# A change to a kernel

A Trainium2 kernel in raw Bass. Each change is traced through the code before it is run; then its result is given, and at the end why.

## The inputs

From the reference program:

~~~python
kernel_name = 'mk_early_fusion_embed_d1_tok_img768_r4_4d7ee8'
~~~

The reference program's inputs, by name, type and shape:

~~~text
x: float32 [16, 3, 224, 224]
x_txt: int32 [16, 512]
L0_tok_W: float32 [768, 192]
L0_tok_b: float32 [192]
L0_tok_cls: float32 [1, 192]
L0_tok_pos_embed: float32 [1, 197, 192]
L0_txt_basin_coords: float32 [32000, 64]
L0_txt_proj_w: float32 [192, 64]
L0_txt_norm_w: float32 [192]
L0_attn_w_key: float32 [512, 192]
L0_attn_w_value: float32 [512, 192]
L0_attn_w_query: float32 [512, 192]
L0_attn_w_gate: float32 [8, 192]
L0_attn_w_out: float32 [192, 512]
L0_ffn_router_w: float32 [192, 8]
L0_ffn_w_gate: float32 [8, 192, 192]
L0_ffn_w_up: float32 [8, 192, 192]
L0_ffn_w_down: float32 [8, 192, 192]
L0_ffn_ws_gate: float32 [192, 768]
L0_ffn_ws_up: float32 [192, 768]
L0_ffn_ws_down: float32 [768, 192]
L0_ffn_sg_w: float32 [192, 1]
L0_ffn_sg_b: float32 [1]
~~~

## The kernel

This version passes the check below. Parts that the changes do not touch are left out, as marked.

~~~python
import concourse.bass as bass
from concourse import mybir
from contextlib import ExitStack
F32 = mybir.dt.float32
F32R = mybir.dt.float32r
BF16 = mybir.dt.bfloat16
I32 = mybir.dt.int32
U32 = mybir.dt.uint32
ACT = mybir.ActivationFunctionType
ALU = mybir.AluOpType
AX = mybir.AxisListType
P = 128
B, T, D = 16, 709, 192
# ... lines 14 to 17 left out
STEP = 16
NCH = -(-T // STEP)
TPAD = NCH * STEP
# ... lines 21 to 27 left out
DECAY, WRITE = 0.95, 0.1
# ... lines 29 to 31 left out
        last = nc.tensor.matmul(out, lhsT, rhs, start=start and n == 0, stop=stop and n == len(pairs) - 1)
    return last
def pipeline(eng, n, ring, stages, peel=1, turn=None):
    for s in range(ring * peel):
        for lag, body in stages:
            if s >= lag:
                body(s - lag, (s - lag) % ring, (s - lag) // ring)
    with eng.Fori(peel, n // ring) as i:
        if turn:
            turn(i)
        for u in range(ring):
            for lag, body in stages:
                body(ring * i + u - lag, (u - lag) % ring, i + (u - lag) // ring)
    for s in range(n, n + max(lag for lag, _ in stages)):
        for lag, body in stages:
            if s - lag < n:
                body(s - lag, (s - lag) % ring, (s - lag) // ring)
# ... lines 49 to 52 left out
def prepare(nc, I, scratch, W, C):
# ... lines 54 to 56 left out
    with ctx:
# ... lines 58 to 61 left out
        def sem(name):
            sems.append(nc.alloc_semaphore(name))
            return sems[-1]
# ... lines 65 to 164 left out
        def _(sp):
# ... lines 166 to 190 left out
            pipeline(sp, B, 2, [(0, images)])
# ... lines 192 to 197 left out
        def _(pool):
# ... lines 199 to 232 left out
            pipeline(pool, B, 2, [(3, rms_inverse), (0, gather)], peel=2)
        @block.scalar
        def _(act):
# ... lines 236 to 249 left out
            def lead(n):
                hi, cols = pieces[n][1][0], pieces[n][2]
                act.wait_ge(s_raw[n % 2], raw_count[n + 1][n % 2])
                nc.scalar.activation(hi[:, cols], raw[n % 2][:, 0:cols.stop - cols.start], ACT.Copy).then_inc(s_hi, 1)
# ... lines 254 to 256 left out
            def leads(c, b, r):
                if isinstance(c, int) and 2 * c < len(pieces) - 1:
                    lead(2 * c)
                    lead(2 * c + 1)
            def basin_columns(c, b, r):
                act.wait_ge(s_bT, done2(c))
                act.wait_ge(s_emb, free2(c))
                nc.scalar.activation(basinT[b][:, :, :], ps_tT[b][:, 0:2 * P].rearrange("p (j n) -> p j n", j=2), ACT.Copy).then_inc(s_bTc, 1)
# ... lines 265 to 279 left out
            pipeline(act, B, 2, [(4, store_text), (1, basin_columns), (1, store_patches), (2, squares), (0, leads)], peel=2)
            lead(len(pieces) - 1)
        @block.vector
        def _(dve):
# ... lines 284 to 320 left out
            def rests(c, b, r):
                if isinstance(c, int) and 2 * c < len(pieces) - 1:
# ... lines 323 to 341 left out
            pipeline(dve, B, 2, [(3, stage_text), (0, stage_patches), (0, rests), (2, mean_square)], peel=2)
            rest(len(pieces) - 1)
        @block.tensor
        def _(pe):
# ... lines 346 to 382 left out
            pipeline(pe, B, 2, [(1, basin_transposes), (0, patches), (2, embed)])
    nc.clear_and_free_semaphores(sems)
    nc.all_engine_barrier()
def attention_tables(nc, I, scratch, C):
# ... lines 387 to 394 left out
    with ctx:
# ... lines 396 to 399 left out
        def sem(name):
            sems.append(nc.alloc_semaphore(name))
            return sems[-1]
# ... lines 403 to 449 left out
        def _(sp):
# ... lines 451 to 467 left out
            sp.dma_start(dst[DA:D, c0:NCH, :], kqT_b[DB:P, 0:TPAD - c0 * STEP, :].rearrange("d (c s) h -> d c (s h)", s=STEP)).then_inc(s_tab, 16)
# ... lines 469 to 475 left out
        def _(act):
            act.wait_ge(s_wTp, 1)
            for n, wT in enumerate((wkT[0], wkT[1], wvT[0], wvT[1])):
                r = DA if n % 2 == 0 else DB
                nc.scalar.activation(wT[:, :, :], ps[n][0:r, :].rearrange("p (m n) -> p m n", m=4), ACT.Copy).then_inc(s_wT, 1)
            for n in range(2):
                nc.scalar.activation(woT[:, 2 * n:2 * n + 2, :], ps[4 + n][:, 0:2 * D].rearrange("p (m n) -> p m n", m=2), ACT.Copy).then_inc(s_wT, 1)
            nc.scalar.activation(wgT[0][:, :], ps[6][0:DA, 0:NH], ACT.Copy).then_inc(s_wT, 1)
            nc.scalar.activation(wgT[1][:, :], ps[6][0:DB, NH:2 * NH], ACT.Copy).then_inc(s_wT, 1)
# ... lines 485 to 488 left out
            for m in range(4):
                for t in range(2):
                    for n, (a, b) in enumerate(SPLIT):
# ... lines 492 to 494 left out
                        nc.scalar.activation(kvT[:, t, a:b], ps[2 * t + n][:, 0:b - a], ACT.Copy).then_inc(s_kvc, 1)
                for h in (2 * m, 2 * m + 1):
                    for j in range(0, PER, 2):
                        bank = ps[4 + (PER * h + j) % 4]
                        act.wait_ge(s_bank, PER * h + j + 1)
                        if j < 4:
                            a, b = SPLIT[j // 2]
                            nc.scalar.activation(kqT_a[:, a:b, h], bank[:, 0:b - a], ACT.Copy).then_inc(s_evA, 1)
                        else:
# ... lines 504 to 506 left out
                            nc.scalar.activation(rows[0:n, k, 0:D], bank[0:n, 0:D], ACT.Copy)
                            nc.scalar.activation(rows[0:n, k, D:2 * D], bank[0:n, D:2 * D], ACT.Copy, scale=gscale[0:n, k, h:h + 1]).then_inc(s_evA, 1)
# ... lines 509 to 566 left out
                for k, n in enumerate(BLK):
                    bank, c = ps[2 * half + k // 4], k % 4 * P
                    last = nc.tensor.transpose(bank[0:b - a, c:c + n], h0[0:n, k, a:b], ident[0:n, 0:n])
            last.then_inc(s_x0Tp, 1)
            pe.wait_ge(s_x0T, 1)
            for k, n in enumerate(BLK):
                last = mm(nc, ps[4][0:n, k * NH:(k + 1) * NH], [(x0T[q][:, k * P:k * P + n], wgT[q][:, :]) for q in range(2)])
            last.then_inc(s_gl, 1)
            pe.wait_ge(s_gt, 2)
            for m in range(4):
                for t, wT in enumerate((wkT, wvT)):
                    for n, (a, b) in enumerate(SPLIT):
                        if m:
                            pe.wait_ge(s_kvc, 4 * m - 3 + 2 * t + n)
                        mm(nc, ps[2 * t + n][:, 0:b - a], [(wT[q][:, m, :], x0T[q][:, a:b]) for q in range(2)]).then_inc(s_kv, 1)
                pe.wait_ge(s_kvc, 4 * m + 4)
                for h in (2 * m, 2 * m + 1):
                    r = slice(h % 2 * DK, (h % 2 + 1) * DK)
                    for j in range(PER):
                        n = PER * h + j
                        bank = ps[4 + n % 4]
                        if n >= 4:
                            pe.wait_ge(s_evA if j % 2 == 0 else s_evD, (n - 4) // 2 + 1)
                        if j < 4:
                            a, b = SPLIT[j // 2]
                            if j % 2 == 0:
                                out, wcols = bank[:, 0:b - a], slice(0, DA)
                            else:
                                out, wcols = bank[DB * (j // 2):DB * (j // 2) + DB, 0:b - a], slice(DA, D)
                            last = nc.tensor.matmul(out, wq[r, m, wcols], kvT[r, 0, a:b], start=True, stop=True)
                        else:
                            k, s = j - 4, BLK[j - 4]
                            nc.tensor.matmul(bank[0:s, 0:D], kvT[r, 0, k * P:k * P + s], wq[r, m, :], start=True, stop=True)
                            last = nc.tensor.matmul(bank[0:s, D:2 * D], kvT[r, 1, k * P:k * P + s], woT[r, m, :], start=True, stop=True)
                        last.then_inc(s_bank, 1)
    nc.clear_and_free_semaphores(sems)
    nc.all_engine_barrier()
RING = 3
def done(c):
    return c + 1 + RING
def free(c):
    return c + 1
def tokens(nc, I, scratch, C, W):
    ctx = ExitStack()
    sems = []
    with ctx:
        def sb(name, shape, dt=F32):
            return ctx.enter_context(nc.sbuf_tensor(name, shape, dt))
        def ring(name, shape, dt=F32):
            return [sb(f"{name}_{n}", shape, dt) for n in range(RING)]
        def pb(name, shape, dt=F32):
            return ctx.enter_context(nc.psum_tensor(name, shape, dt))
        def sem(name):
            sems.append(nc.alloc_semaphore(name))
            return sems[-1]
        h = ring("h", [P, 2, D])
        x1 = ring("x1", [P, 2, D])
# ... lines 624 to 629 stand in the diff
        rs1 = ring("rs1", [P, 2])
        st2 = ring("st2", [P, 2, 6])
        mv2 = ring("mv2", [P, 2, 2])
        ve2 = ring("ve2", [P, 2])
        rs2 = ring("rs2", [P, 2])
        x1a = ring("x1a", [DA, 2 * P])
        x1b = ring("x1b", [DB, 2 * P])
        x2a = ring("x2a", [DA, 2 * P])
        x2b = ring("x2b", [DB, 2 * P])
        kqa = ring("kqa", [DA, P])
        kqb = ring("kqb", [DB, P])
        kqvo = ring("kqvo", [P, 2 * D])
        sc = ring("sc", [P, 2 * P])
        Ma = ring("Ma", [DA, D])
        Mb = ring("Mb", [DB, D])
        Msa = ring("Msa", [DA, D])
        Msb = ring("Msb", [DB, D])
        lg = ring("lg", [P, 2, NE + 1])
        mx = ring("mx", [P, 2, 8])
        ix = ring("ix", [P, 2, 8], U32)
        ixf = ring("ixf", [P, 2, 2])
        oh = ring("oh", [P, 4, NE])
        ohs = ring("ohs", [P, 2, NE], BF16)
        ld = ring("ld", [P, NE], BF16)
        pb8 = ring("pb8", [P, 2, NE])
        prod = ring("prod", [P, 4, NE])
        slf = ring("slf", [P, 4])
        slu = ring("slu", [P, 4], U32)
        ps_x1, ps_sc, ps_o, ps_m, ps_x2, ps_lg, ps_pos = [pb(n, [P, 512]) for n in
                                                          ("ps_x1", "ps_sc", "ps_o", "ps_m", "ps_x2", "ps_lg", "ps_pos")]
        s_h_in = [sem(f"h_in{n}") for n in range(RING)]
        s_k_in = [sem(f"k_in{n}") for n in range(RING)]
        s_h2_out = [sem(f"h2_out{n}") for n in range(RING)]
        s_x2T_out = [sem(f"x2T_out{n}") for n in range(RING)]
        s_scat = [sem(f"scattered{n}") for n in range(RING)]
        s_init = sem("init")
        s_apart_dve, s_apart_pool = sem("apart_dve"), sem("apart_pool")
        s_st1, s_ag1, s_ve1, s_rs1 = sem("stats1"), sem("aggr1"), sem("var1"), sem("rstd1")
        s_x1, s_hx = sem("x1"), sem("hx")
        s_x1Tp, s_x1T = sem("x1T_product"), sem("x1T")
        s_scp, s_sc = sem("score_product"), sem("scores")
        s_om, s_mp = sem("attention_product"), sem("write_product")
# ... lines 672 to 678 stand in the diff
        s_oh, s_ohs = sem("onehot"), sem("onehot_sum")
        s_ld = sem("load_done")
        s_posp, s_pb8, s_prod, s_slf, s_slot = sem("pos_product"), sem("pos_base"), sem("pos_chosen"), sem("slot_float"), sem("slot")
        block = ctx.enter_context(nc.Block())
        ident = C["ident"]
        c16 = DECAY ** STEP
        hb = scratch["hbuf"]
        def at(dram, c):
            return dram[bass.ds(c, 1)].rearrange("c a b -> (c a) b")
        @block.sync
        def _(sp):
            def loads(c, b, r):
                sp.wait_ge(s_hx, free(c))
                src = hb[bass.ds(c * STEP, STEP), :, :].rearrange("t (k a) d -> (t k) (a d)", a=2)
                sp.dma_start(h[b][:, :, :].rearrange("p a d -> p (a d)"), src).then_inc(s_h_in[b], 16)
            def tables(c, b, r):
                sp.wait_ge(s_om, free(c))
                sp.dma_start(kqa[b][:, :], at(scratch["kqT"], c)[0:DA, :]).then_inc(s_k_in[b], 16)
                sp.dma_start(kqb[b][:, :], at(scratch["kqT"], c)[DA:D, :]).then_inc(s_k_in[b], 16)
                src = scratch["kqvo"][bass.ds(c * STEP, STEP), :, :].rearrange("s h d -> (s h) d")
                sp.dma_start(kqvo[b][:, :], src).then_inc(s_k_in[b], 16)
            def stores(c, b, r):
                sp.wait_ge(s_h2, done(c))
                sp.dma_start(at(scratch["h2"], c), h2[b][:, :, :].rearrange("p a d -> p (a d)")).then_inc(s_h2_out[b], 16)
                sp.wait_ge(s_x2T, done(c))
                sp.dma_start(at(scratch["x2T"], c)[0:DA, :], x2a[b][:, :]).then_inc(s_x2T_out[b], 16)
                sp.dma_start(at(scratch["x2T"], c)[DA:D, :], x2b[b][:, :]).then_inc(s_x2T_out[b], 16)
            for b in range(RING):
                sp.sem_inc(s_h2_out[b], 16)
                sp.sem_inc(s_x2T_out[b], 32)
            pipeline(sp, NCH, RING, [(0, loads), (6, stores), (1, tables)], peel=2)
            for b in range(RING):
                sp.wait_ge(s_h2_out[b], 16 * (NCH // RING) + 16)
                sp.wait_ge(s_x2T_out[b], 32 * (NCH // RING) + 32)
        @block.gpsimd
        def _(pool):
            for s in (s_rs1, s_rs2):
                pool.sem_inc(s, RING)
            pool.wait_ge(s_init, 1)
            def norm1(c, b, r):
                pool.wait_ge(s_ve1, done(c))
                nc.gpsimd.tensor_tensor(rs1[b][:, :], ve1[b][:, :], C["neghalf"][:, 0:2], ALU.pow).then_inc(s_rs1, 1)
            def norm2(c, b, r):
                pool.wait_ge(s_ve2, done(c))
# ... lines 723 to 738 stand in the diff
                act.wait_ge(s_M, done(c - 1))
                nc.scalar.activation(Msa[b][:, :], Ma[b][:, :], ACT.Copy, scale=c16)
                nc.scalar.activation(Msb[b][:, :], Mb[b][:, :], ACT.Copy, scale=c16).then_inc(s_Ms, 1)
            def x2_columns(c, b, r):
                act.wait_ge(s_x2Tp, done(c))
# ... lines 744 to 755 stand in the diff
            nc.vector.memset(Mb[0][:, :], 0.0)
            nc.vector.memset(ld[0][:, :], 0.0).then_inc(s_init, 1)
            dve.wait_ge(s_init, 1)
            for s in (s_st1, s_ag1, s_ve1, s_x1, s_hx, s_sc, s_M, s_h2, s_st2, s_ag2, s_ve2, s_x2, s_lg, s_mx, s_ix,
                      s_ixf, s_oh, s_ohs, s_ld, s_pb8, s_prod, s_slf, s_slot):
                dve.sem_inc(s, RING)
            def stats1(c, b, r):
                dve.wait_ge(s_h_in[b], 16 * r + 16)
                nc.vector.bn_stats(st1[b][:, 0, :], h[b][:, 0, :])
                nc.vector.bn_stats(st1[b][:, 1, :], h[b][:, 1, :]).then_inc(s_st1, 1)
                dve.wait_ge(s_st1, done(c))
                dve.sem_inc(s_apart_dve, 1)
                nc.vector.bn_aggr(mv1[b][:, 0, :], st1[b][:, 0, :])
                nc.vector.bn_aggr(mv1[b][:, 1, :], st1[b][:, 1, :]).then_inc(s_ag1, 1)
                dve.wait_ge(s_ag1, done(c))
                nc.vector.tensor_scalar(ve1[b][:, :], mv1[b][:, :, 1], LN_EPS, None, ALU.add).then_inc(s_ve1, 1)
            def normed1(c, b, r):
                dve.wait_ge(s_rs1, done(c))
                for half in range(2):
                    last = nc.vector.tensor_scalar(x1[b][:, half, :], h[b][:, half, :], mv1[b][:, half, 0:1],
                                                   rs1[b][:, half:half + 1], ALU.subtract, ALU.mult)
                last.then_inc(s_x1, 1)
                dve.wait_ge(s_x1, done(c))
                nc.vector.tensor_tensor(hx[b][:, :, :], h[b][:, :, :], x1[b][:, :, :], ALU.add).then_inc(s_hx, 1)
            def masked(c, b, r):
                dve.wait_ge(s_scp, done(c))
                nc.vector.tensor_tensor(sc[b][:, :], ps_sc[:, 0:2 * P], C["maskf"][:, :, :, :].rearrange("p a s b -> p (a s b)"),
                                        ALU.mult).then_inc(s_sc, 1)
            def state(c, b, r):
                dve.wait_ge(s_mp, done(c))
                dve.wait_ge(s_Ms, done(c))
                dve.wait_ge(s_om, done(c - 2))
                n = (b + 1) % RING
                nc.vector.scalar_tensor_tensor(out=Ma[n][:, :], in0=ps_m[:, 0:D], scalar=c16, in1=Msa[b][:, :],
                                               op0=ALU.mult, op1=ALU.add)
                nc.vector.scalar_tensor_tensor(out=Mb[n][:, :], in0=ps_m[0:DB, D:2 * D], scalar=c16, in1=Msb[b][:, :],
                                               op0=ALU.mult, op1=ALU.add).then_inc(s_M, 1)
            def residual(c, b, r):
                dve.wait_ge(s_om, done(c))
                dve.wait_ge(s_h2_out[b], 16 * r + 16)
                nc.vector.scalar_tensor_tensor(out=h2[b][:, :, :], in0=ps_o[:, 0:2 * D].rearrange("p (a d) -> p a d", a=2),
                                               scalar=C["decay"][:, 0:1], in1=hx[b][:, :, :],
                                               op0=ALU.mult, op1=ALU.add).then_inc(s_h2, 1)
                dve.wait_ge(s_h2, done(c))
                nc.vector.bn_stats(st2[b][:, 0, :], h2[b][:, 0, :])
                nc.vector.bn_stats(st2[b][:, 1, :], h2[b][:, 1, :]).then_inc(s_st2, 1)
                dve.wait_ge(s_st2, done(c))
                dve.sem_inc(s_apart_dve, 1)
                nc.vector.bn_aggr(mv2[b][:, 0, :], st2[b][:, 0, :])
                nc.vector.bn_aggr(mv2[b][:, 1, :], st2[b][:, 1, :]).then_inc(s_ag2, 1)
                dve.wait_ge(s_ag2, done(c))
                nc.vector.tensor_scalar(ve2[b][:, :], mv2[b][:, :, 1], LN_EPS, None, ALU.add).then_inc(s_ve2, 1)
            def choose(c, b, r):
                dve.wait_ge(s_lgp, done(c))
                nc.vector.tensor_copy(lg[b][:, :, :], ps_lg[:, 0:2 * (NE + 1)].rearrange("p (a e) -> p a e", a=2)).then_inc(s_lg, 1)
                dve.wait_ge(s_lg, done(c))
                dve.sem_inc(s_apart_dve, 1)
                nc.vector.max(mx[b][:, 0, :], lg[b][:, 0, 0:NE])
                nc.vector.max(mx[b][:, 1, :], lg[b][:, 1, 0:NE]).then_inc(s_mx, 1)
                dve.wait_ge(s_mx, done(c))
                dve.sem_inc(s_apart_dve, 1)
                nc.vector.max_index(ix[b][:, 0, :], mx[b][:, 0, :], lg[b][:, 0, 0:NE])
                nc.vector.max_index(ix[b][:, 1, :], mx[b][:, 1, :], lg[b][:, 1, 0:NE]).then_inc(s_ix, 1)
                nc.vector.tensor_tensor(C["pre"][:, bass.ds(2 * c, 2), 0:1], mx[b][:, :, 0:1], mx[b][:, :, 1:2], ALU.subtract)
                nc.vector.tensor_scalar(C["pre"][:, bass.ds(2 * c, 2), 1:2], lg[b][:, :, NE:NE + 1], C["sgb"][:, 0:1], None, ALU.add)
                dve.wait_ge(s_ix, done(c))
                nc.vector.tensor_copy(ixf[b][:, :, :], ix[b][:, :, 0:2]).then_inc(s_ixf, 1)
                dve.wait_ge(s_ixf, done(c))
                nc.vector.tensor_tensor(oh[b][:, :, :], C["iota8"][:, :].unsqueeze(1).to_broadcast([P, 4, NE]),
                                        ixf[b][:, :, :].rearrange("p a (k o) -> p (a k) o", o=1).to_broadcast([P, 4, NE]),
                                        ALU.is_equal).then_inc(s_oh, 1)
                dve.wait_ge(s_oh, done(c))
                pair = oh[b][:, :, :].rearrange("p (a k) e -> p a k e", k=2)
# ... lines 829 to 836 stand in the diff
                last.then_inc(s_x2, 1)
            def slots(c, b, r):
                n = (b + 1) % RING
                dve.wait_ge(s_ohs, done(c))
                nc.vector.tensor_tensor(pb8[b][:, 0, :], ohs[b][:, 0, :], ohs[b][:, 1, :], ALU.add).then_inc(s_ld, 1)
                dve.wait_ge(s_ld, 2 * c + RING + 1)
                nc.vector.tensor_tensor(ld[n][:, :], ld[b][:, :], pb8[b][:, 0, :], ALU.add).then_inc(s_ld, 1)
                dve.wait_ge(s_ld, 2 * c + RING + 2)
                dve.wait_ge(s_posp, done(c))
                nc.vector.tensor_tensor(pb8[b][:, :, :], ps_pos[:, 0:2 * NE].rearrange("p (a e) -> p a e", a=2),
                                        C["ebase"][:, :].unsqueeze(1).to_broadcast([P, 2, NE]), ALU.add).then_inc(s_pb8, 1)
                dve.wait_ge(s_pb8, done(c))
                nc.vector.tensor_tensor(prod[b][:, :, :].rearrange("p (a k) e -> p a k e", k=2),
                                        oh[b][:, :, :].rearrange("p (a k) e -> p a k e", k=2),
                                        pb8[b][:, :, :].unsqueeze(2).to_broadcast([P, 2, 2, NE]), ALU.mult).then_inc(s_prod, 1)
                dve.wait_ge(s_prod, done(c))
                nc.vector.reduce_sum(slf[b][:, :], prod[b][:, :, :], AX.X).then_inc(s_slf, 1)
                dve.wait_ge(s_slf, done(c))
                nc.vector.tensor_copy(C["slots"][:, bass.ds(c, 1), :].rearrange("p c k -> p (c k)"), slf[b][:, :])
                nc.vector.tensor_copy(slu[b][:, :], slf[b][:, :]).then_inc(s_slot, 1)
            pipeline(dve, NCH, RING, [(4, residual), (1, normed1), (5, normed2), (2, masked), (2, state), (7, slots), (6, choose), (0, stats1)],
                     peel=3)
            dve.wait_ge(s_ld, 2 * NCH + RING)
            nc.vector.tensor_copy(C["load"][:, :], ld[NCH % RING][:, :])
        @block.tensor
        def _(pe):
            for s in (s_x1Tp, s_scp, s_om, s_mp, s_x2Tp, s_lgp, s_posp):
                pe.sem_inc(s, RING)
            pe.wait_ge(s_init, 1)
            def columns(out, x, s):
                for half in range(2):
                    nc.tensor.transpose(out[:, half * P:(half + 1) * P], x[:, half, 0:DA], ident[:, :])
                    last = nc.tensor.transpose(out[0:DB, (2 + half) * P:(3 + half) * P], x[:, half, DA:D], ident[:, :])
                last.then_inc(s, 1)
            def x1_transposes(c, b, r):
                pe.wait_ge(s_x1, done(c))
                pe.wait_ge(s_x1T, done(c - 1))
                columns(ps_x1, x1[b], s_x1Tp)
            def scores(c, b, r):
                pe.wait_ge(s_x1T, done(c))
                pe.wait_ge(s_k_in[b], 48 * r + 48)
                pe.wait_ge(s_sc, done(c - 1))
                mm(nc, ps_sc[:, 0:2 * P], [(kqa[b][:, :], x1a[b][:, :]), (kqb[b][:, :], x1b[b][:, :])]).then_inc(s_scp, 1)
            def attend(c, b, r):
                pe.wait_ge(s_sc, done(c))
                pe.wait_ge(s_M, done(c - 1))
                pe.wait_ge(s_h2, done(c - 1))
                for half in range(2):
                    t = slice(half * P, (half + 1) * P)
                    last = mm(nc, ps_o[:, half * D:(half + 1) * D],
                       [(sc[b][:, t], kqvo[b][:, D:2 * D]), (x1a[b][:, t], Ma[b][:, :]), (x1b[b][:, t], Mb[b][:, :])])
                last.then_inc(s_om, 1)
            def writes(c, b, r):
                pe.wait_ge(s_k_in[b], 48 * r + 48)
                pe.wait_ge(s_M, done(c - 1))
                mm(nc, ps_m[:, 0:D], [(kqvo[b][:, 0:DA], kqvo[b][:, D:2 * D])])
                mm(nc, ps_m[0:DB, D:2 * D], [(kqvo[b][:, DA:D], kqvo[b][:, D:2 * D])]).then_inc(s_mp, 1)
            def x2_transposes(c, b, r):
                pe.wait_ge(s_x2, done(c))
                pe.wait_ge(s_x2T, done(c - 1))
                columns(ps_x2, x2[b], s_x2Tp)
            def logits(c, b, r):
                pe.wait_ge(s_x2T, done(c))
                pe.wait_ge(s_lg, done(c - 1))
                for half in range(2):
                    t = slice(half * P, (half + 1) * P)
                    last = mm(nc, ps_lg[:, half * (NE + 1):(half + 1) * (NE + 1)],
                              [(x2a[b][:, t], W["rw_a"][:, :]), (x2b[b][:, t], W["rw_b"][:, :])])
                last.then_inc(s_lgp, 1)
            def positions(c, b, r):
                pe.wait_ge(s_ohs, done(c))
                pe.wait_ge(s_ld, 2 * c + RING)
                pe.wait_ge(s_pb8, done(c - 1))
                mm(nc, ps_pos[:, 0:NE], [(C["tri"][:, :], ohs[b][:, 0, :]), (C["ones"][:, :], ld[b][:, :])])
                mm(nc, ps_pos[:, NE:2 * NE], [(C["tri"][:, :], ohs[b][:, 1, :]), (C["ones"][:, :], ohs[b][:, 0, :]),
                                              (C["ones"][:, :], ld[b][:, :])]).then_inc(s_posp, 1)
            pipeline(pe, NCH, RING, [(2, scores), (2, writes), (6, logits), (7, positions), (1, x1_transposes), (5, x2_transposes),
                                (3, attend)], peel=3)
    nc.clear_and_free_semaphores(sems)
    nc.all_engine_barrier()
GATE_UP, DOWN = 2, 5
FIELDS = 7
# ... lines 919 to 921 left out
def experts(nc, scratch, C, W):
    ctx = ExitStack()
    sems = []
    with ctx:
# ... lines 926 to 931 left out
        def sem(name):
            sems.append(nc.alloc_semaphore(name))
            return sems[-1]
# ... lines 935 to 969 left out
        s_xh, s_xl, s_xT, s_xc, s_gu, s_sg, s_hm = (sem(n) for n in
                                                    ("x_lead", "x_rest", "xT", "x_copied", "gate_up", "silu", "hidden"))
# ... lines 972 to 978 left out
        def _(pool):
# ... lines 980 to 989 left out
            def x_rest(t, b, r):
                pool.wait_ge(s_xh, tile_done(t))
                rest(nc.gpsimd, xs2[b % 2], xt[b]).then_inc(s_xl, 1)
            pipeline(pool, NTILE, TURN, [(0, x_rest)])
        @block.sync
        def _(sp):
# ... lines 996 to 999 left out
            def load(t, b, r):
                if not (isinstance(t, int) and t < TURN):
# ... lines 1002 to 1004 left out
            def store(t, b, r):
                sp.wait_ge(s_y, tile_done(t))
                sp.dma_start(scratch["ys"][bass.ds(t * P, P), :], y[b][:, :]).then_inc(s_y_out[b], 16)
            pipeline(sp, NTILE, TURN, [(7, store), (0, load)], peel=2)
# ... lines 1009 to 1011 left out
        def _(act):
            for s in (s_xh, s_sg, s_hh, s_hc, s_y):
                act.sem_inc(s, TURN)
            def x_lead(t, b, r):
                act.wait_ge(s_x_in[b], 16 * r + 16)
                act.wait_ge(s_xT, tile_done(t - 2))
                nc.scalar.activation(xs2[b % 2][:, 0:D], xt[b][:, :], ACT.Copy).then_inc(s_xh, 1)
# ... lines 1019 to 1022 left out
            def h_lead(t, b, r):
                act.wait_ge(s_hm, tile_done(t))
                act.wait_ge(s_hT, tile_done(t - 2))
                nc.scalar.activation(hs2[b % 2][:, 0:HE], hm[b % 2][:, :], ACT.Copy).then_inc(s_hh, 1)
            def h_copy(t, b, r):
                act.wait_ge(s_hT, tile_done(t))
                act.wait_ge(s_yp, tile_done(t - 2))
                nc.scalar.activation(hc[b % 2][:, :, :].rearrange("p a n -> p (a n)"), ps_hT[b % 2][:, 0:3 * P], ACT.Copy).then_inc(s_hc, 1)
            def y_copy(t, b, r):
                act.wait_ge(s_yp, tile_done(t))
                act.wait_ge(s_y_out[b], 16 * r + 16)
                nc.scalar.activation(y[b][:, :], ps_y[b % 2][:, 0:D], ACT.Copy).then_inc(s_y, 1)
            pipeline(act, NTILE, TURN, [(3, h_lead), (0, x_lead), (2, silu), (5, y_copy), (4, h_copy)], peel=2)
        @block.vector
        def _(dve):
# ... lines 1038 to 1085 left out
            pipeline(dve, NTILE, TURN, [(3, h_rest), (1, x_copy), (2, hidden)])
        @block.tensor
        def _(pe):
# ... lines 1089 to 1106 left out
            def expert(t, b, lag):
                if isinstance(t, int):
# ... lines 1109 to 1125 left out
            pipeline(pe, NTILE, TURN, [(GATE_UP, gate_up), (1, x_columns), (DOWN, down), (4, h_columns)], peel=2,
# ... lines 1127 to 1129 left out
def combine(nc, scratch, C, W, out):
# ... lines 1131 to 1133 left out
    with ctx:
        def sb(name, shape, dt=F32):
            return ctx.enter_context(nc.sbuf_tensor(name, shape, dt))
        def ring(name, shape, dt=F32):
            return [sb(f"{name}_{n}", shape, dt) for n in range(RING)]
        def pb(name, shape, dt=F32):
            return ctx.enter_context(nc.psum_tensor(name, shape, dt))
        def sem(name):
            sems.append(nc.alloc_semaphore(name))
            return sems[-1]
        th = sb("th", [P, 2 * NCH, 2])
        beta = sb("beta", [P, 2 * NCH])
        gg = sb("gg", [P, 2 * NCH, 2])
        xa = ring("xa", [P, 2 * P])
        xb = ring("xb", [P, 2 * P])
        h2 = ring("h2c", [P, 2, D])
        xah = ring("xah", [P, 2 * P], F32R)
        xal = ring("xal", [P, 2 * P], F32R)
        xbh = ring("xbh", [P, 2 * P], F32R)
        sg = [sb(f"sgs_{n}", [P, 4 * P]) for n in range(MP)]
        pm = [sb(f"pm_{n}", [P, 4 * P]) for n in range(MP)]
        ph = ring("ph", [P, MP, 4 * P], F32R)
        pl = ring("pl", [P, MP, 4 * P], F32R)
        over = sb("over", [P, NE, NCH * 4])
        gidx = sb("gidx", [P, NCH, 4], U32)
        slu = ring("sluc", [P, 4], U32)
        yy = ring("yy", [P, 4, D])
        oo = ring("oo", [P, 2, D])
        ps_g = [pb(f"ps_g{n}", [P, 512]) for n in range(MP)]
        ps_u = [pb(f"ps_u{n}", [P, 512]) for n in range(MP)]
        ps_d = pb("ps_d", [P, 512])
        s_th, s_gs, s_gates = sem("gate_tanhs"), sem("gate_step"), sem("gates_done")
        s_x_in = [sem(f"xc_in{n}") for n in range(RING)]
        s_h2_in = [sem(f"h2c_in{n}") for n in range(RING)]
        s_y_in = [sem(f"yc_in{n}") for n in range(RING)]
        s_o_out = [sem(f"o_out{n}") for n in range(RING)]
        s_over, s_gidx = sem("jumps_chosen"), sem("gather_rows")
        s_slu, s_apart = sem("slots_copied"), sem("apart_c")
        s_xh, s_xl = sem("xc_lead"), sem("xc_rest")
        s_g, s_sg, s_pm, s_ph, s_pl = (sem(n) for n in ("shared_gate_up", "shared_silu", "shared_hidden", "hidden_lead", "hidden_rest"))
        s_d, s_o1, s_o2, s_o = sem("shared_down"), sem("sum1"), sem("sum2"), sem("sum3")
        block = ctx.enter_context(nc.Block())
        def at(dram, c):
            return dram[bass.ds(c, 1)].rearrange("c a b -> (c a) b")
        def done3(c, m):
            return MP * c + m + 1 + MP
        @block.sync
        def _(sp):
            def loads(c, b, r):
                sp.wait_ge(s_xl, free(c))
                sp.dma_start(xa[b][:, :], at(scratch["x2T"], c)[0:DA, :]).then_inc(s_x_in[b], 16)
                for q in (0, DB):
                    sp.dma_start(xb[b][q:q + DB, :], at(scratch["x2T"], c)[DA:D, :]).then_inc(s_x_in[b], 16)
                sp.wait_ge(s_o1, free(c))
                sp.dma_start(h2[b][:, :, :].rearrange("p a d -> p (a d)"), at(scratch["h2"], c)).then_inc(s_h2_in[b], 16)
            def store(c, b, r):
                sp.wait_ge(s_o, done(c))
                steps = T - c * STEP if isinstance(c, int) and c == NCH - 1 else STEP
                for half in range(2):
                    dst = out.rearrange("(k a) t d -> a t k d", a=2)[half, bass.ds(c * STEP, steps), :, :]
# ... lines 1194 to 1200 stand in the diff
        def _(pool):
            pool.sem_inc(s_slu, RING)
            pool.wait_ge(s_gidx, 1)
            def gather(c, b, r):
                pool.wait_ge(s_o, free(c))
                nc.gpsimd.tensor_copy(slu[b][:, :], gidx[:, bass.ds(c, 1), :].rearrange("p c k -> p (c k)")).then_inc(s_slu, 1)
                pool.wait_ge(s_slu, done(c))
                pool.sem_inc(s_apart, 1)
                for j in range(4):
                    nc.gpsimd.indirect_dma_start(yy[b][:, j, :], None, scratch["ys"],
                                                 bass.IndirectOffsetOnAxis(ap=slu[b][:, j:j + 1], axis=0)).then_inc(s_y_in[b], 16)
            pipeline(pool, NCH, RING, [(0, gather)])
        @block.scalar
        def _(act):
            nc.scalar.activation(th[:, :, :], C["pre"][:, :, :], ACT.Tanh, scale=0.5).then_inc(s_th, 1)
            act.sem_inc(s_xh, RING)
            for s in (s_sg, s_ph):
                act.sem_inc(s, MP)
            def x_lead(c, b, r):
                act.wait_ge(s_x_in[b], 48 * r + 48)
                act.wait_ge(s_g, done3(c - RING, MP - 1) if not isinstance(c, int) or c >= RING else 1)
                nc.scalar.activation(xah[b][:, :], xa[b][:, :], ACT.Copy)
                nc.scalar.activation(xbh[b][:, :], xb[b][:, :], ACT.Copy).then_inc(s_xh, 1)
            def silus(c, b, r):
                for m in range(MP):
                    act.wait_ge(s_g, done3(c, m))
                    act.wait_ge(s_pm, done3(c - 1, m))
                    nc.scalar.activation(sg[m][:, :], ps_g[m][:, :], ACT.Silu).then_inc(s_sg, 1)
                    act.wait_ge(s_pm, done3(c, m))
                    if m == 0:
                        act.wait_ge(s_d, free(c))
                    nc.scalar.activation(ph[b][:, m, :], pm[m][:, :], ACT.Copy).then_inc(s_ph, 1)
            pipeline(act, NCH, RING, [(0, x_lead), (1, silus)])
        @block.vector
        def _(dve):
            flat = C["slots"][:, :, :].rearrange("p c k -> p (c k)")
            for e in range(1, NE):
                last = nc.vector.tensor_scalar(over[:, e, :], flat, float(e * CAP), C["jump"][:, e - 1:e], ALU.is_ge, ALU.mult)
            last.then_inc(s_over, 1)
            dve.wait_ge(s_over, 1)
            nc.vector.reduce_sum(over[:, 0, :], over[:, 1:NE, :].rearrange("p e n -> p n e"), AX.X).then_inc(s_over, 1)
            dve.wait_ge(s_over, 2)
            nc.vector.tensor_tensor(gidx[:, :, :].rearrange("p c k -> p (c k)"), flat, over[:, 0, :], ALU.subtract).then_inc(s_gidx, 1)
            dve.wait_ge(s_th, 1)
            nc.vector.tensor_scalar(C["gates"][:, :, 2:3], th[:, :, 1:2], 0.5, 0.5, ALU.mult, ALU.add)
            nc.vector.tensor_scalar(beta[:, :].unsqueeze(2), th[:, :, 1:2], -0.5, 0.5, ALU.mult, ALU.add)
            nc.vector.tensor_scalar(gg[:, :, 0:1], th[:, :, 0:1], 0.5, 0.5, ALU.mult, ALU.add)
            nc.vector.tensor_scalar(gg[:, :, 1:2], th[:, :, 0:1], -0.5, 0.5, ALU.mult, ALU.add).then_inc(s_gs, 1)
            dve.wait_ge(s_gs, 1)
            nc.vector.tensor_tensor(C["gates"][:, :, 0:2], gg[:, :, :], beta[:, :].unsqueeze(2).to_broadcast([P, 2 * NCH, 2]),
                                    ALU.mult).then_inc(s_gates, 1)
            dve.wait_ge(s_gates, 1)
            for s in (s_xl, s_o1, s_o2, s_o):
                dve.sem_inc(s, RING)
            for s in (s_pm, s_pl):
                dve.sem_inc(s, MP)
            def x_rest(c, b, r):
                dve.wait_ge(s_xh, done(c))
                nc.vector.tensor_tensor(xal[b][:, :], xa[b][:, :], xah[b][:, :].bitcast(F32), ALU.subtract)
                nc.vector.tensor_tensor(xbh[b][DB:P, :], xb[b][DB:P, :], xbh[b][DB:P, :].bitcast(F32), ALU.subtract).then_inc(s_xl, 1)
            def hiddens(c, b, r):
                for m in range(MP):
                    dve.wait_ge(s_sg, done3(c, m))
                    dve.wait_ge(s_pl, done3(c - 1, m))
                    nc.vector.tensor_tensor(pm[m][:, :], sg[m][:, :], ps_u[m][:, :], ALU.mult).then_inc(s_pm, 1)
                    dve.wait_ge(s_ph, done3(c, m))
                    nc.vector.tensor_tensor(pl[b][:, m, :], pm[m][:, :], ph[b][:, m, :].bitcast(F32), ALU.subtract).then_inc(s_pl, 1)
            def sums(c, b, r):
                dve.wait_ge(s_h2_in[b], 16 * r + 16)
                dve.wait_ge(s_d, done(c))
                dve.wait_ge(s_o_out[b], 32 * r + 32)
                for half in range(2):
                    last = nc.vector.scalar_tensor_tensor(
                        out=oo[b][:, half, :], in0=ps_d[:, half * D:(half + 1) * D],
                        scalar=C["gates"][:, bass.ds(2 * c + half, 1), 2:3].rearrange("p a k -> p (a k)"), in1=h2[b][:, half, :],
                        op0=ALU.mult, op1=ALU.add)
                last.then_inc(s_o1, 1)
                dve.wait_ge(s_y_in[b], 64 * r + 64)
                for k, s_in, s_out in ((0, s_o1, s_o2), (1, s_o2, s_o)):
                    dve.wait_ge(s_in, done(c))
                    for half in range(2):
                        last = nc.vector.scalar_tensor_tensor(
                            out=oo[b][:, half, :], in0=yy[b][:, 2 * half + k, :],
# ... lines 1284 to 1290 stand in the diff
            pe.sem_inc(s_d, RING)
            def gate_up(c, b, r):
                pe.wait_ge(s_xl, done(c))
                (wah, wal), (wbh, wbl) = W["sgu_a"], W["sgu_b"]
                for m in range(MP):
                    pe.wait_ge(s_pm, done3(c - 1, m))
                    for bank, w0 in ((ps_g[m], 0), (ps_u[m], HS)):
                        for k in range(2):
                            f = slice(w0 + (2 * m + k) * P, w0 + (2 * m + k + 1) * P)
                            last = mm(nc, bank[:, k * 2 * P:(k + 1) * 2 * P],
                                      [(wah[:, f], xah[b][:, :]), (wah[:, f], xal[b][:, :]), (wal[:, f], xah[b][:, :]),
                                       (wbh[:, f], xbh[b][:, :]), (wbl[:, f], xbh[b][:, :])])
                    last.then_inc(s_g, 1)
            def down(c, b, r):
                pe.wait_ge(s_pl, done3(c, MP - 1))
                pe.wait_ge(s_o1, done(c - 1))
                wh, wl = W["sdn"]
                for half in range(2):
                    pairs = []
                    for m in range(2 * MP):
                        t = slice(m % 2 * 2 * P + half * P, m % 2 * 2 * P + (half + 1) * P)
                        hi, lo, w = ph[b][:, m // 2, t], pl[b][:, m // 2, t], slice(m * D, (m + 1) * D)
                        pairs += [(hi, wh[:, w]), (lo, wh[:, w]), (hi, wl[:, w])]
                    last = mm(nc, ps_d[:, half * D:(half + 1) * D], pairs)
                last.then_inc(s_d, 1)
            pipeline(pe, NCH, RING, [(1, gate_up), (2, down)])
    nc.clear_and_free_semaphores(sems)
    nc.all_engine_barrier()
def launch_program(nc, I, out):
    scratch = {
        "hbuf": nc.dram_tensor("hbuf", (TPAD, B, D), F32, kind="Internal").ap(),
        "kqT": nc.dram_tensor("kqT", (NCH, D, P), F32, kind="Internal").ap(),
        "kqvo": nc.dram_tensor("kqvo", (TPAD, NH, 2 * D), F32, kind="Internal").ap(),
        "x2T": nc.dram_tensor("x2T", (NCH, D, 2 * P), F32, kind="Internal").ap(),
        "h2": nc.dram_tensor("h2", (NCH, P, 2 * D), F32, kind="Internal").ap(),
        "xs": nc.dram_tensor("xs", (ROWS, D), F32, kind="Internal").ap(),
        "ys": nc.dram_tensor("ys", (NTILE * P, D), F32, kind="Internal").ap(),
    }
    ctx = ExitStack()
    with ctx:
        def sb(name, shape, dt=F32):
            return ctx.enter_context(nc.sbuf_tensor(name, shape, dt))
        W = {name: (sb(name + "_hi", [P, n], F32R), sb(name + "_lo", [P, n], F32R))
             for name, n in (("gu_a", NE * 2 * HE), ("gu_b", NE * 2 * HE), ("dn_a", NE * D), ("dn_b", NE * D),
                             ("sgu_a", 2 * HS), ("sgu_b", 2 * HS), ("sdn", HS // P * D))}
        W["rw_a"] = sb("rw_a", [DA, NE + 1])
        W["rw_b"] = sb("rw_b", [DB, NE + 1])
        C = {"ident": sb("ident", [P, P]), "tri": sb("tri", [P, P], BF16), "ones": sb("ones", [P, P], BF16),
             "neghalf": sb("neghalf", [P, 8]), "iota8": sb("iota8", [P, NE]), "ebase": sb("ebase", [P, NE]),
             "partf": sb("partf", [P, 1]), "maskf": sb("maskf", [P, 2, STEP, HB]), "decay": sb("decay", [P, 2]),
             "sgb": sb("sgb", [P, 1]),
             "slots": sb("slots", [P, NCH, 4]), "jump": sb("jump", [P, NE]), "pre": sb("pre", [P, 2 * NCH, 2]), "gates": sb("gates", [P, 2 * NCH, 3]),
             "load": sb("load", [P, NE], BF16)}
        prepare(nc, I, scratch, W, C)
        attention_tables(nc, I, scratch, C)
        tokens(nc, I, scratch, C, W)
        experts(nc, scratch, C, W)
# ... lines 1348 to 1367 left out
~~~

## The check

Each version is built for the chip and then run in the instruction-level simulator with its race detector on. The run must end, and the outputs must be finite and agree with the reference within bounds. A version can fail by a data race, a semaphore race, a deadlock, NaN or inf, wrong values, a read of memory that it has not written, or a refusal by the build. The simulator fills memory that was never written with NaN and refuses most reads of bytes that still belong to an earlier tile.

## Change 1, to the kernel above

~~~diff
--- before.py
+++ after.py
@@ -624,6 +624,7 @@
         hx = ring("hx", [P, 2, D])
         h2 = ring("h2s", [P, 2, D])
         x2 = ring("x2", [P, 2, D])
+        x2r = ring("x2r", [P, 2, D])
         st1 = ring("st1", [P, 2, 6])
         mv1 = ring("mv1", [P, 2, 2])
         ve1 = ring("ve1", [P, 2])
@@ -672,7 +673,7 @@
         s_Ms, s_M = sem("M_scaled"), sem("M")
         s_h2 = sem("h2_done")
         s_st2, s_ag2, s_ve2, s_rs2 = sem("stats2"), sem("aggr2"), sem("var2"), sem("rstd2")
-        s_x2 = sem("x2_done")
+        s_x2, s_x2r = sem("x2_done"), sem("x2_rows")
         s_x2Tp, s_x2T = sem("x2T_product"), sem("x2T_copied")
         s_lgp, s_lg = sem("logit_product"), sem("logits")
         s_mx, s_ix, s_ixf = sem("top8"), sem("top8_index"), sem("index_float")
@@ -723,16 +724,17 @@
                 nc.gpsimd.tensor_tensor(rs2[b][:, :], ve2[b][:, :], C["neghalf"][:, 0:2], ALU.pow).then_inc(s_rs2, 1)
             def scatter(c, b, r):
                 pool.wait_ge(s_slot, done(c))
+                pool.wait_ge(s_x2r, done(c))
                 pool.sem_inc(s_apart_pool, 1)
                 for j in range(4):
                     nc.gpsimd.indirect_dma_start(scratch["xs"], bass.IndirectOffsetOnAxis(ap=slu[b][:, j:j + 1], axis=0),
-                                                 x2[b][:, j // 2, :], None).then_inc(s_scat[b], 16)
+                                                 x2r[b][:, j // 2, :], None).then_inc(s_scat[b], 16)
             pipeline(pool, NCH, RING, [(4, norm2), (0, norm1), (7, scatter)], peel=3)
             for b in range(RING):
                 pool.wait_ge(s_scat[b], 64 * (NCH // RING))
         @block.scalar
         def _(act):
-            for s in (s_x1T, s_x2T, s_Ms):
+            for s in (s_x1T, s_x2T, s_x2r, s_Ms):
                 act.sem_inc(s, RING)
             act.wait_ge(s_init, 1)
             def decay_state(c, b, r):
@@ -744,12 +746,17 @@
                 act.wait_ge(s_x2T_out[b], 32 * r + 32)
                 nc.scalar.activation(x2a[b][:, :], ps_x2[:, 0:2 * P], ACT.Copy)
                 nc.scalar.activation(x2b[b][:, :], ps_x2[0:DB, 2 * P:4 * P], ACT.Copy).then_inc(s_x2T, 1)
+            def x2_rows(c, b, r):
+                act.wait_ge(s_x2, done(c))
+                if not (isinstance(r, int) and r == 0):
+                    act.wait_ge(s_scat[b], 64 * r)
+                nc.scalar.activation(x2r[b][:, :, :], x2[b][:, :, :], ACT.Copy).then_inc(s_x2r, 1)
             def x1_columns(c, b, r):
                 act.wait_ge(s_x1Tp, done(c))
                 act.wait_ge(s_om, free(c))
                 nc.scalar.activation(x1a[b][:, :], ps_x1[:, 0:2 * P], ACT.Copy)
                 nc.scalar.activation(x1b[b][:, :], ps_x1[0:DB, 2 * P:4 * P], ACT.Copy).then_inc(s_x1T, 1)
-            pipeline(act, NCH, RING, [(2, decay_state), (1, x1_columns), (5, x2_columns)], peel=2)
+            pipeline(act, NCH, RING, [(2, decay_state), (6, x2_rows), (1, x1_columns), (5, x2_columns)], peel=3)
         @block.vector
         def _(dve):
             nc.vector.memset(Ma[0][:, :], 0.0)
@@ -829,8 +836,7 @@
                 nc.vector.tensor_tensor(ohs[b][:, :, :], pair[:, :, 0, :], pair[:, :, 1, :], ALU.add).then_inc(s_ohs, 1)
             def normed2(c, b, r):
                 dve.wait_ge(s_rs2, done(c))
-                if not (isinstance(r, int) and r == 0):
-                    dve.wait_ge(s_scat[b], 64 * r)
+                dve.wait_ge(s_x2r, free(c))
                 for half in range(2):
                     last = nc.vector.tensor_scalar(x2[b][:, half, :], h2[b][:, half, :], mv2[b][:, half, 0:1],
                                                    rs2[b][:, half:half + 1], ALU.subtract, ALU.mult)
@@ -1194,7 +1200,7 @@
                     sp.dma_start(dst, oo[b][0:steps * HB, half, :]).then_inc(s_o_out[b], 16)
             for b in range(RING):
                 sp.sem_inc(s_o_out[b], 32)
-            pipeline(sp, NCH, RING, [(0, loads), (4, store)], peel=2)
+            pipeline(sp, NCH, RING, [(0, loads), (5, store)], peel=2)
             for b in range(RING):
                 sp.wait_ge(s_o_out[b], 32 * (NCH // RING) + 32)
         @block.gpsimd
@@ -1284,7 +1290,7 @@
                             scalar=C["gates"][:, bass.ds(2 * c + half, 1), k:k + 1].rearrange("p a k -> p (a k)"), in1=oo[b][:, half, :],
                             op0=ALU.mult, op1=ALU.add)
                     last.then_inc(s_out, 1)
-            pipeline(dve, NCH, RING, [(0, x_rest), (2, sums), (1, hiddens)])
+            pipeline(dve, NCH, RING, [(1, hiddens), (0, x_rest), (3, sums)])
         @block.tensor
         def _(pe):
             pe.sem_inc(s_g, MP)
~~~

### Trace

1. The diff, in order.
 - New ring `x2r`: three fp32 SBUF buffers `[P, 2, D]`, 1536 B per partition each, 4608 B in all.
 - New semaphore `s_x2r`, raised by `RING` = 3 on the scalar engine.
 - `scatter` adds `pool.wait_ge(s_x2r, done(c))` and sends `x2r[b]` instead of `x2[b]`.
 - New scalar stage `x2_rows`, lag 6, waiting on `s_x2` and `s_scat[b]`; the scalar peel goes from 2 to 3.
 - `normed2` drops the vector engine's wait on `s_scat[b]` and waits `s_x2r` at `free(c)`.
 - In `combine`, `store` goes from lag 4 to 5, `sums` from lag 2 to 3, and `hiddens` now precedes `x_rest`.

2. Numbers. T = 709 and STEP = 16 give NCH = 45, so 15 turns of the ring. `done(c)` = c+4 and `free(c)` = c+1 = `done(c-3)`, with every such semaphore started at 3.

3. The new copy, first trips. `x2_rows(0)` waits `s_x2` >= 4, then writes `x2r[0]` and raises `s_x2r` to 4. `scatter(0)` waits `s_x2r` >= 4, so every byte is written first. An fp32 SBUF-to-SBUF Copy is legal on ScalarE.

4. The peel. With peel 3 the unrolled part is s = 0..8, so `x2_rows` runs c = 0, 1, 2 with r = 0 and skips the scatter wait. The loop starts at i = 3 with r = 3 + (0-6)//3 = 1 and c = 3. It waits `s_scat[0]` >= 64, which is four DMAs of 16 from `scatter(0)`. The count is exact: `scatter(3)` cannot be issued until `s_x2r` reaches 7. The overwrite of `x2r[b]` is closed by `act.wait_ge(s_scat[b], 64 * r)`.

5. Does `normed2(c)` overwrite `x2[b]` while the transposes of c-3 still read it? The new wait says `x2_rows(c-3)` is done. On the scalar queue `x2_columns(c-3)` (trip c+2) waits `s_x2Tp` before `x2_rows(c-3)` (trip c+3), so the tensor reads are over too. For c = 0..2 the wait is 1..3, met by the initial 3.

6. Can the tokens pipelines lock? `x2_rows(s-6)` at scalar trip s needs vector trip s-1 (`normed2`) and the scatter of s-9, whose slots come from vector trip s-2. `normed2(c)` at vector trip c+5 needs scalar trip c+3. `scatter(c)` at Pool trip c+7 needs scalar trip c+6. Every edge goes to an earlier trip, so no cycle forms.

7. What else did the removed wait guard? `dve.wait_ge(s_scat[b], 64 * r)` was the vector engine's only direct wait on scatter completion. `slots(c)` ends with `nc.vector.tensor_copy(slu[b][:, :], slf[b][:, :])`. `scatter(c-3)` reads `slu[b][:, j:j + 1]` as its row offsets. Formerly `normed2(c)`, two vector trips earlier, proved that scatter complete. Now an indirect chain is needed.

8. Steady chain for `slots(c)`. It waits `s_posp` at `done(c)`. On the tensor queue `positions(c)` is at trip c+7, just after `logits(c+1)` of the same trip. `logits(c+1)` waits `s_x2T` at `done(c+1)`, raised by `x2_columns(c+1)` at scalar trip c+6. In that trip `x2_rows(c)` stands before it and has waited for the completion of `scatter(c-3)`. For c = 3 that means `scatter(0)` and `slu[0]`. A middle c = 20 gives `logits(21)`, `x2_columns(21)` and `x2_rows(20)`, which waits for `scatter(17)`. The chain holds.

9. The tail. c = 43 uses `logits(44)`, `x2_columns(44)` at scalar trip 49, and `x2_rows(43)` in the same trip: `scatter(40)` is covered. For c = 44 there is no `logits(45)` and no `x2_columns(45)`. `positions(44)` follows `logits(44)`, which reaches back only to `x2_rows(43)`, hence `scatter(40)`, slot 1. `slots(44)` writes `slu[2]`, and its earlier reader is `scatter(41)`.

10. Does another path order `scatter(41)` before `slots(44)`? `x2_rows(44)`, which waits `s_scat[2]` >= 896, is at scalar trip 50, after the last `x2_columns`, and signals only `s_x2r`, consumed by `scatter(44)`. `normed2(44)` waits `s_x2r` >= 45, that is `x2_rows(41)`, not the scatter. Its `s_rs2` comes from `norm2(44)` at Pool trip 48, which stands before `scatter(41)` in that trip's order (norm2, norm1, scatter). `masked` and `state` ended with c = 44 at vector trip 46. `residual(44)` depends on `s_om` and `s_h2_out`, neither of which follows scatter completion. `s_ohs`, `s_ld` and `s_pb8` are the vector engine's own. So not even the issue of `scatter(41)` is ordered before the write of `slu[2]`.

11. Consequence. The vector engine's last overwrite of `slu[2]` and the offset read of `scatter(41)` are unordered. In time they lie about three drain trips apart, so values would probably survive. The Trainium skill's DMA page makes the full completion semaphore the ordering an author has, and no such wait lies on this path.

12. `combine`. `sums(c)` at vector trip c+3 needs `down(c)` at tensor trip c+2, which needs `sums(c-1)` at vector trip c+2. `loads(s)` issues `xa` and `xb` before its `s_o1` wait for `sums(s-3)` in vector trip s, so `x_lead(s)` is not held by it. `hiddens(s-1)` needs `silus(s-1)`, behind only `x_lead(s)`. `store(c-3)` is at sync trip c+2, ahead of `sums(c)`. No cycle appears.

13. Hazards in `combine`. `ps_d` is guarded by `s_o1`, `oo` by `s_o_out`, `yy` and its `slu` by `s_o`, and `pl` by the `s_ph` wait behind `s_d`. The last partial store, c = 44, still falls in the Python tail. Moving the stages breaks none of these.

14. Weighing. Copy, peel, counts and both pipelines close. The one open place is `slu[2]` between `scatter(41)` and `slots(44)`, left bare by the dropped vector-side scatter wait. A detector that follows semaphore order should report it as a data race. If it judges only overlap in simulated time, the version would likely pass. The forecast is a data race.

Verdict before the run: it fails with a data race (chance of passing: 38 in 100).

### Result

The version failed with a data race.

~~~text
RaceCondition: Single-core race (core 0)
WRITE(slu_2) without proper synchronization with prior op READ(slu_2) that updates scattered2 to 848, but this WRITE only waited on scattered2 >= 832 since its last clear or decrement (17 increments before that are not counted).
Prior Instruction I-2039 :  PL DMACopy out=[dt.float32@xs_set:[[192, 94208], [1, 192]]] in=[dt.float32@x2r_2_set:[[384, 128], [1, 192]], dt.uint32@slu_2_set:[[4, 128], [1, 1]], R[Pool_last_index_2037]] queue=qPoolDynamic mode=Copy oob_is_err=True cce_op=AluOpType.bypass single_packet=False ant_dge_precooked=False  update:S[scattered2]+=16
Current Instruction I-3287 : DVE TensorCopy out=[dt.uint32@slu_2_set:[[4, 128], [1, 4]]] in=[dt.float32@slf_2_set:[[4, 128], [1, 4]]]  update:S[slot]++1
~~~

## Trying a fix

Steps 9 to 11 found this fault. `update`ing scattered2 to 848 = 832 + 16 is the first DMA of `scatter(41)`; the DVE TensorCopy into slu_2 is that of `slots(44)`, covered only to 832, `scatter(38)`. A vector-side `s_scat` wait at 896 is needed.

~~~diff
--- before.py
+++ after.py
@@ -814,4 +814,6 @@
                 nc.vector.tensor_scalar(ve2[b][:, :], mv2[b][:, :, 1], LN_EPS, None, ALU.add).then_inc(s_ve2, 1)
             def choose(c, b, r):
+                if not (isinstance(r, int) and r == 0):
+                    dve.wait_ge(s_scat[b], 64 * r)
                 dve.wait_ge(s_lgp, done(c))
                 nc.vector.tensor_copy(lg[b][:, :, :], ps_lg[:, 0:2 * (NE + 1)].rearrange("p (a e) -> p a e", a=2)).then_inc(s_lg, 1)
~~~

`choose(44)` waits 64 * 14 = 896 one vector trip before `slots(44)`, so all four offset reads of `scatter(41)` precede the write. In `choose` the loop's first `r` is 1; in `slots` it would be 0. `scatter(c-3)` is at Pool trip c+4, before vector trip c+6, so no cycle forms, and `scatter(c)` raises the count only after `slots(c)`. The main risk is a race in `combine` that this one hid; none is apparent. Chance of passing: 90 in 100.

The patched version passed the check.

The run confirms that the wait closes the race and that no second fault shows; the patched version was not run on a chip. The patch cures the fault. The wait stands one vector trip before the write it guards, so `choose(c)` can no longer overlap an unfinished `scatter(c-3)`; directly before the `slu` copy in `slots` is another place. "A vector-side `s_scat` wait at 896 is needed" is too strong: another engine's wait, signalled to the vector engine, would also do.

## Why change 1 failed

The rule, from the code's semaphores, is that in this kernel, where no drain or barrier lies between, the vector engine's write of `slu` must be ordered, by its own engine's wait or through a chain of other waits, after the full completion count of the scatter that reads the old offsets. Before the change `dve.wait_ge(s_scat[b], 64 * r)` in `normed2` gave it. On a chip the Trainium skill has engines synchronize only through semaphores, with a DMA's full increment as its completion, so a late scatter could read new offsets; no chip run shows it.

The trace in hindsight. The forecast was right. Steps 9 and 10 decided it, and both hold. Step 6's "Every edge goes to an earlier trip" holds only for the waits the change adds: `scatter(c)` also waits `s_slot` from `slots(c)`, in the vector trip of the same number. Its finding of no cycle stands, for the patched version keeps these waits and ran to its end. The doubt left in step 14, whether the detector follows semaphore order or only overlap in simulated time, is settled for this checker: it objected to the missing wait. The surmise in step 11 that values "would probably survive" is a guess that no run tested. The trace named no second fault, and the patched run showed none.

To carry over. When a wait is moved along with the buffer it was written for, list every other buffer that the operation it waited on reads or writes, here `slu` as well as `x2`. Check any indirect ordering that replaces it through the last drain trips, where the stage of the next chunk that it leans on, here `logits(c+1)`, no longer exists.
